# Position of the per-tile `rank` matmuls in the tensor engine's schedule for the adjacency and routing phase

A Trainium2 kernel in raw Bass, reviewed for correctness before it was run.

## The reference

~~~python
import numpy as np
import jax
import jax.numpy as jnp
def _softmax(x, axis=-1):
    return jax.nn.softmax(x, axis=axis)
def _gelu(x):
    return jax.nn.gelu(x, approximate=True)
def _silu(x):
    return jax.nn.silu(x)
def _sigmoid(x):
    return jax.nn.sigmoid(x)
def _layernorm(x, axis=-1, eps=1e-05):
    m = jnp.mean(x, axis=axis, keepdims=True)
    v = jnp.var(x, axis=axis, keepdims=True)
    return (x - m) / jnp.sqrt(v + eps)
def _scatter_add(tgt, idx, src, axis=0):
    return tgt.at[idx].add(src)
def _segment_sum(src, seg, n):
    return jax.ops.segment_sum(src, seg, n)
kernel_name = 'mk_adj_ffn_d1_adj_r2_a0482b'
def setup_inputs(seed: int=0):
    np.random.seed(seed)
    _w = jnp.asarray
    def _rec_inputs():
        import jax
        import jax.numpy as jnp
        _gk = jax.random.key(seed)
        x = -0.0002928 + 1 * jax.random.normal(jax.random.fold_in(_gk, 1), (3327, 256), jnp.float32)
        _a = jax.random.bernoulli(jax.random.fold_in(_gk, 2), 0.00961827, (3327, 3327))
        _a = jnp.logical_or(_a, jnp.eye(3327, dtype=bool))
        _af = _a.astype(jnp.float32)
        _af = _af * jax.random.uniform(jax.random.fold_in(_gk, 3), (3327, 3327), jnp.float32, 0.05, 1)
        adj = _af
        return (x, adj)
    x, adj = _rec_inputs()
    def _L0_gnn_setup():
        import jax, jax.numpy as jnp
        import numpy as np
        N = 4096
        D = 256
        key = jax.random.key(seed)
        k1, k2 = jax.random.split(key)
        inp = jax.random.normal(k1, (N, D), dtype=jnp.float32)
        A = jax.random.uniform(k2, (N, N), dtype=jnp.float32)
        W = jnp.ones((D,), dtype=jnp.float32)
        return {'input': inp, 'A': A, 'W': W}
    _L0_gnn_all = _L0_gnn_setup()
    _L0_gnn_in = {k: v for k, v in _L0_gnn_all.items() if k in ('W',)}
    del _L0_gnn_all
    def _L0_ffn_setup():
        import jax, jax.numpy as jnp
        import numpy as np
        D_MODEL = 256
        HIDDEN = 1024
        N_EXPERTS = 8
        TOP_K = 2
        key = jax.random.key(seed)
        ks = jax.random.split(key, 7)
        B, S = (4, 1024)
        s1 = 1.0 / np.sqrt(D_MODEL)
        s2 = 1.0 / np.sqrt(HIDDEN)
        return {'x': jax.random.normal(ks[0], (B, S, D_MODEL), dtype=jnp.float32), 'W1': jax.random.normal(ks[1], (N_EXPERTS, D_MODEL, HIDDEN), dtype=jnp.float32) * s1, 'b1': jnp.zeros((N_EXPERTS, HIDDEN), dtype=jnp.float32), 'W2': jax.random.normal(ks[2], (N_EXPERTS, HIDDEN, D_MODEL), dtype=jnp.float32) * s2, 'b2': jnp.zeros((N_EXPERTS, D_MODEL), dtype=jnp.float32), 'Wg': jax.random.normal(ks[3], (D_MODEL, N_EXPERTS), dtype=jnp.float32) * s1, 'bg': jnp.zeros((N_EXPERTS,), dtype=jnp.float32)}
    _L0_ffn_all = _L0_ffn_setup()
    _L0_ffn_in = {k: v for k, v in _L0_ffn_all.items() if k in ('W1', 'b1', 'W2', 'b2', 'Wg', 'bg')}
    del _L0_ffn_all
    return {'x': x, 'adj': adj, 'L0_gnn_W': _L0_gnn_in['W'], 'L0_ffn_W1': _L0_ffn_in['W1'], 'L0_ffn_b1': _L0_ffn_in['b1'], 'L0_ffn_W2': _L0_ffn_in['W2'], 'L0_ffn_b2': _L0_ffn_in['b2'], 'L0_ffn_Wg': _L0_ffn_in['Wg'], 'L0_ffn_bg': _L0_ffn_in['bg']}
def reference(x, adj, L0_gnn_W, L0_ffn_W1, L0_ffn_b1, L0_ffn_W2, L0_ffn_b2, L0_ffn_Wg, L0_ffn_bg):
    import jax
    import jax.numpy as jnp
    def _L0_gnn_ref(input, A, W):
        import jax, jax.numpy as jnp
        import numpy as np
        N = 4096
        D = 256
        hidden = input * W
        return A @ hidden
    def _L0_ffn_ref(x, W1, b1, W2, b2, Wg, bg):
        import jax, jax.numpy as jnp
        import numpy as np
        D_MODEL = 256
        HIDDEN = 1024
        N_EXPERTS = 8
        TOP_K = 2
        gate_scores = jnp.einsum('bsd,de->bse', x, Wg) + bg
        topk_scores, topk_idx = jax.lax.top_k(gate_scores, TOP_K)
        topk_weights = jax.nn.softmax(topk_scores, axis=-1)
        h = jax.nn.relu(jnp.einsum('bsd,edh->bseh', x, W1) + b1)
        expert_outputs = jnp.einsum('bseh,ehd->bsed', h, W2) + b2
        topk_out = jnp.take_along_axis(expert_outputs, topk_idx[..., None], axis=-2)
        return jnp.sum(topk_out * topk_weights[..., None], axis=-2)
    x = x + _L0_gnn_ref(_layernorm(x, axis=-1), adj, L0_gnn_W)
    x = x + _L0_ffn_ref(_layernorm(x, axis=-1)[None], L0_ffn_W1, L0_ffn_b1, L0_ffn_W2, L0_ffn_b2, L0_ffn_Wg, L0_ffn_bg)[0]
    return x
_drawn_inputs = setup_inputs
def setup_inputs(seed=0):
    import zlib
    import numpy as np
    out = dict(_drawn_inputs(seed))
    spreads = {'L0_gnn_W': (1.0, 0.2),
     'L0_ffn_b1': (0.0, 0.579),
     'L0_ffn_b2': (0.0, 0.409),
     'L0_ffn_bg': (0.0, 0.1)}
    factors = {}
    for name, (base, spread) in spreads.items():
        noise = np.random.default_rng([zlib.crc32(name.encode()), seed]).standard_normal(out[name].shape)
        drawn = base * np.exp(spread * noise) if base else spread * noise
        out[name] = jnp.asarray(drawn.astype(out[name].dtype))
    for name, factor in factors.items():
        out[name] = (out[name] * factor).astype(out[name].dtype)
    return out
~~~

## The kernel before

This version passed the check below.

Parts that the change does not touch are left out, as marked.

~~~python
import concourse.bass as bass
from concourse import mybir
from contextlib import ExitStack
f32 = mybir.dt.float32
f16 = mybir.dt.float16
bf16 = mybir.dt.bfloat16
i32 = mybir.dt.int32
u32 = mybir.dt.uint32
ALU = mybir.AluOpType
ACT = mybir.ActivationFunctionType
AX = mybir.AxisListType
P = 128
N = 3327
D = 256
H = 1024
E = 8
TOPK = 2
EPS = 1e-5
NT = (N + P - 1) // P
NP = NT * P
LAST = N - (NT - 1) * P
LAST16 = LAST // 16 * 16
KD = D // P
KH = H // P
GROUPS = [(0, 5), (5, 5), (10, 4), (14, 4), (18, 4), (22, 4)]
NG = len(GROUPS)
GW = 5 * P
NBUF = 3
AHEAD = 2
PAIRS = NT // 2
S_ADJ = 2.0 ** 6
S_HID = 2.0 ** 4
S_W = 2.0 ** 8
S_X = 2.0 ** 5
S_H = 2.0 ** 4
NH = 2
S = NH * P
TILES = (TOPK * N + E * (S - 1)) // S
LEAST = (TOPK * N + S - 1) // S
CAP = (N + S - 1) // S * S + S
SPARE = E * CAP
DUMP = SPARE + (TILES - LEAST) * S
XROWS = DUMP + TOPK
C_SLO, C_SHI, C_ELO, C_TOK, XW = D, D + 1, D + 2, D + 3, D + 4
SROWS = NP + S
def gnn_moe(nc, x, adj, gnn_w, w1, b1, w2, b2, wg, bg, out):
    ctx = ExitStack()
    with ctx:
        def sb(name, shape, dt):
            return ctx.enter_context(nc.sbuf_tensor(name, shape, dt))
        def pb(name, shape, dt=f32):
            return ctx.enter_context(nc.psum_tensor(name, shape, dt))
        def sem(name):
            return ctx.enter_context(nc.semaphore(name))
        x_rows = nc.dram_tensor("x_rows", [XROWS, XW], f32, kind="Internal").ap()
        sums = nc.dram_tensor("sums", [SROWS, D], f32, kind="Internal").ap()
# ... lines 57 to 116 left out
        XCUT = [0, 5, 10, 15, 20, NT - 1]
# ... lines 118 to 138 left out
        def need(eng, s, v):
            if not isinstance(v, int) or v > 0:
                eng.wait_ge(s, v)
        def hold(eng):
            eng.nop(nofuse=True)
        HIDDEN_BY = []
# ... lines 145 to 155 left out
        def load_rows(eng, dst, src, i, s):
            if isinstance(i, int) and i == NT - 1:
                eng.dma_start(dst[0:LAST16], src[i * P:i * P + LAST16, :]).then_inc(s, 16)
                eng.dma_start(dst[LAST16:LAST], src[i * P + LAST16:N, :]).then_inc(s, 16)
            else:
                eng.dma_start(dst, src[bass.ds(i * P, P), :]).then_inc(s, 16)
        def two(i):
            return 2 if isinstance(i, int) and i == NT - 1 else 1
        def words(region):
            return region.rearrange("p a b c -> p (a b c)").bitcast(f32)
        KB = KH // 2
# ... lines 167 to 185 left out
        KT = -(-N // S)
# ... lines 187 to 210 left out
        LOOPED = (TILES - 3) // 2
# ... lines 212 to 219 left out
        def there(t):
            return not isinstance(t, int) or 0 <= t < TILES
        with nc.Block() as block:
            @block.sync
            def _(sp):
# ... lines 225 to 241 left out
                def body(r, weights):
                    for s in range(2):
                        i = 2 * r + s
                        need(sp, tposed, NG * (i - 1))
                        load_rows(sp, adj_in[:, s, 0:N], adj, i, adj_ld[s])
                        if not (isinstance(i, int) and i < 2):
                            store_x1(i - 2, s)
                            sp.wait_ge(x1_st[s], 16 * r)
# ... lines 250 to 270 left out
            def _(act):
# ... lines 272 to 289 left out
                def body(r, weights):
                    for s in range(2):
                        i = 2 * r + s
                        for g, (b0, nb) in enumerate(GROUPS):
                            n = NG * i + g
                            if isinstance(i, int) and i == 0:
                                for j in HIDDEN_BY[g]:
                                    hidden_pair(j)
                            act.wait_ge(tposed, n + 1)
                            need(act, mm_done, n - NBUF + 1)
                            nc.scalar.activation(adjT[:, g % NBUF, 0, 0:nb * P], tp[g % 2][:, 0:nb * P],
                                                 ACT.Copy, scale=S_ADJ).then_inc(adj_hi, 1)
                            if g == 2 and not (isinstance(i, int) and i == 0):
                                root(i - 1, 1 - s)
                            if g == 5 and not (isinstance(i, int) and i == 0):
                                gate_in(i - 1)
                            if weights and g in (1, 4):
                                split(r - 1, 2 * s + (g == 4))
                def root(i, s):
# ... lines 309 to 328 left out
            def _(pool):
# ... lines 330 to 377 left out
                def body(r, weights):
                    for s in range(2):
                        i = 2 * r + s
                        for u in ((2 * s, 2 * s + 1) if weights else ()):
# ... lines 382 to 392 left out
                            nc.gpsimd.tensor_tensor(lo, src, hi, ALU.subtract).then_inc(w_lo, 1)
                        if not (isinstance(i, int) and i < 2):
                            dispatch(i - 2, s)
                def dispatch(i, s):
# ... lines 397 to 435 left out
                                             ALU.mult))
                step(nc.vector.tensor_reduce(start_t, cmp_w, axis=AX.X, op=ALU.add))
                step(nc.vector.tensor_tensor(start_t, iota_t[:, :], start_t, ALU.subtract))
                step(nc.vector.tensor_scalar(base_f, e_raw, float(CAP), None, ALU.mult))
                step(nc.vector.scalar_tensor_tensor(base_i[:, :], start_t, float(S), base_f, ALU.mult, ALU.add))
                step(nc.vector.tensor_scalar(e_f[:, :], e_raw, float(E - 1), None, ALU.min))
                step(nc.vector.tensor_copy(e_i[:, :], e_f[:, :]))
            @block.vector
            def _(dve):
                for t in range(NT):
                    if t in XCUT:
                        dve.wait_ge(x_in[XCUT.index(t)], 16 if t < NT - 1 else 32)
                    nc.vector.bn_stats(stats_x[:, t, :], x_all[:, t, :]).then_inc(stats1, 1)
                    if t:
                        dve.wait_ge(stats1, t)
                        nc.vector.bn_aggr(mv_x[:, t - 1, :], stats_x[:, t - 1, :]).then_inc(mv1, 1)
                dve.wait_ge(stats1, NT)
                nc.vector.bn_aggr(mv_x[:, NT - 1, :], stats_x[:, NT - 1, :]).then_inc(mv1, 1)
                dve.wait_ge(sd1, 1)
                nc.vector.reciprocal(rstd_x, sd_x).then_inc(rstd1, 1)
                dve.wait_ge(rstd1, 1)
                nc.vector.scalar_tensor_tensor(shift_x, mv_x[:, :, 0], -1.0, rstd_x, ALU.mult, ALU.mult) \
                    .then_inc(shift1, 1)
                def norm_hidden(j):
                    dve.wait_ge(shift1, 1)
                    need(dve, hid_hi, j - 1)
                    t = 2 * j + 1
                    nc.vector.tensor_scalar(hid32[:, j % 2, 1, :], x_all[:, t, :], rstd_x[:, t:t + 1],
                                            shift_x[:, t:t + 1], ALU.mult, ALU.add).then_inc(norm1b, 1)
                def hidden_pair(j):
                    if j < PAIRS:
                        norm_hidden(j)
                    if j:
                        lo_hidden(dve, j - 1)
                def body(r, weights):
                    for s in range(2):
                        i = 2 * r + s
                        first = isinstance(i, int) and i == 0
                        second = isinstance(i, int) and i < 2
                        for g, (b0, nb) in enumerate(GROUPS):
                            n = NG * i + g
                            if first:
                                for j in HIDDEN_BY[g]:
                                    hidden_pair(j)
                            dve.wait_ge(adj_hi, n + 1)
                            nc.vector.scalar_tensor_tensor(adjT[:, g % NBUF, 1, 0:nb * P], tp[g % 2][:, 0:nb * P],
                                                           S_ADJ, adjT[:, g % NBUF, 0, 0:nb * P], ALU.mult,
                                                           ALU.subtract).then_inc(adj_lo, 1)
                            if g == 0 and not second:
                                choose(i - 2, s)
                            if g == 1 and not first:
                                residual(i - 1, 1 - s, r if s else r - 1)
                            if g == 2 and not second:
                                mark(i - 2, s)
                            if g == 3 and not first:
                                normalise(i - 1, 1 - s, r if s else r - 1)
                            if g == 5 and not second:
                                positions(i - 2, s)
                def residual(i, s, turn):
                    dve.wait_ge(mm_done, NG * (i + 1))
                    dve.wait_ge(xin_ld[s], 16 * turn + 16 * two(i))
                    scale = 1.0 / (S_ADJ * S_HID)
                    nc.vector.scalar_tensor_tensor(xin[:, s, :], acc[s][:, 0, :], scale, xin[:, s, :], ALU.mult,
                                                   ALU.add).then_inc(x1a, 1)
                    dve.wait_ge(x1a, i + 1)
                    nc.vector.scalar_tensor_tensor(xin[:, s, :], acc[s][:, 1, :], scale, xin[:, s, :], ALU.mult,
                                                   ALU.add).then_inc(x1b, 1)
                    dve.wait_ge(x1b, i + 1)
                    nc.vector.bn_stats(stats[:, :], xin[:, s, :]).then_inc(st2, 1)
                    dve.wait_ge(st2, i + 1)
                    hold(dve)
                    nc.vector.bn_aggr(mv[:, :], stats[:, :]).then_inc(mv2, 1)
                def normalise(i, s, turn):
                    dve.wait_ge(sd2, i + 1)
                    nc.vector.reciprocal(rstd[:, :], sd[:, :]).then_inc(rstd2, 1)
                    dve.wait_ge(rstd2, i + 1)
                    need(dve, sent[s], 32 * turn)
                    nc.vector.tensor_scalar(row[:, s, 0:D], xin[:, s, :], mv[:, 0:1], rstd[:, :], ALU.subtract,
                                            ALU.mult).then_inc(norm2, 1)
                    nc.vector.tensor_copy(row[:, s, C_TOK:XW], tok[:, bass.ds(i, 1)]).then_inc(tok_rdy, 1)
                def choose(i, s):
                    dve.wait_ge(gate_done, i + 1)
                    nc.vector.tensor_tensor(score[:, :], scores_ps, bgs[:, :], ALU.add).then_inc(sc_rdy, 1)
                    dve.wait_ge(sc_rdy, i + 1)
                    hold(dve)
                    nc.vector.max(top[:, :], score[:, :]).then_inc(top_rdy, 1)
                    dve.wait_ge(top_rdy, i + 1)
                    nc.vector.tensor_scalar(below[:, :], score[:, :], top[:, 0:1], None, ALU.subtract) \
                        .then_inc(below_rdy, 1)
                    nc.vector.max_index(topix[:, :], top[:, :], score[:, :]).then_inc(ix_rdy, 1)
                    dve.wait_ge(ix_rdy, i + 1)
                    nc.vector.tensor_copy(topf[:, :], topix[:, 0:TOPK]).then_inc(ixf_rdy, 1)
                    dve.wait_ge(ixf_rdy, i + 1)
                    nc.vector.tensor_tensor(row[:, s, C_ELO:C_ELO + 1], topf[:, 0:1], topf[:, 1:2], ALU.min) \
                        .then_inc(e_rdy, 1)
                    nc.vector.tensor_tensor(ehi[:, :], topf[:, 0:1], topf[:, 1:2], ALU.max).then_inc(e_rdy, 1)
                def mark(i, s):
                    dve.wait_ge(e_rdy, 2 * i + 2)
                    for c, which in enumerate((row[:, s, C_ELO:C_ELO + 1], ehi[:, :])):
                        nc.vector.tensor_scalar(hot[:, c, :], iota_e[:, :], which, live[:, bass.ds(i, 1)],
                                                ALU.is_equal, ALU.mult).then_inc(hot_rdy, 1)
                    dve.wait_ge(hot_rdy, 2 * i + 2)
                    nc.vector.tensor_tensor(both[:, :], hot[:, 0, :], hot[:, 1, :], ALU.add).then_inc(both_rdy, 1)
                    dve.wait_ge(below_rdy, i + 1)
                    for c in range(TOPK):
                        nc.vector.scalar_tensor_tensor(junk[:, c, :], hot[:, c, :], 1.0, below[:, :], ALU.mult,
                                                       ALU.mult, accum_out=row[:, s, C_SLO + c:C_SLO + c + 1]) \
                            .then_inc(slo_rdy, 1)
                    dve.wait_ge(both_rdy, i + 1)
                    nc.vector.tensor_tensor(count[:, 1 - s, :], count[:, s, :], both[:, :], ALU.add) \
                        .then_inc(count_rdy, 1)
                def positions(i, s):
                    dve.wait_ge(rank_done, i + 1)
                    nc.vector.tensor_tensor(place[:, :], rank_ps, region[:, :], ALU.add).then_inc(place_rdy, 1)
                    dve.wait_ge(place_rdy, i + 1)
                    for c in range(TOPK):
                        nc.vector.scalar_tensor_tensor(junk[:, c, :], hot[:, c, :], 1.0, place[:, :], ALU.mult,
                                                       ALU.mult, accum_out=posf[:, c:c + 1]).then_inc(posf_rdy, 1)
                    dve.wait_ge(posf_rdy, 2 * i + 2)
                    dve.wait_ge(slo_rdy, 2 * i + 2)
                    dve.wait_ge(tok_rdy, i + 1)
                    nc.vector.tensor_tensor(pos[:, s, :], posf[:, :],
                                            dump[:, bass.ds(i, 1), :].rearrange("p a c -> p (a c)"),
                                            ALU.add).then_inc(pos_rdy, 1)
                dve.wait_ge(const_set, 3)
                dve.wait_ge(const_ld, 64)
                pairs(dve, body)
                choose(NT - 2, 0)
                mark(NT - 2, 0)
                residual(NT - 1, 1, PAIRS - 1)
                normalise(NT - 1, 1, PAIRS - 1)
                positions(NT - 2, 0)
                choose(NT - 1, 1)
                mark(NT - 1, 1)
                positions(NT - 1, 1)
                slot_tables(dve)
            @block.tensor
            def _(pe):
                def turn_adj(i, s, g, r):
                    b0, nb = GROUPS[g]
                    n = NG * i + g
                    if g == 0:
                        pe.wait_ge(adj_ld[s], 16 * r + 16 * two(i))
                    need(pe, adj_lo, n - 1)
                    for b in range(nb):
                        last = nc.tensor.transpose(tp[g % 2][:, b * P:(b + 1) * P],
                                                   adj_in[:, s, (b0 + b) * P:(b0 + b + 1) * P], ident[:, :])
                    last.then_inc(tposed, 1)
                def product(i, s, g):
                    b0, nb = GROUPS[g]
                    pe.wait_ge(adj_lo, NG * i + g + 1)
                    if isinstance(i, int) and i == 0:
                        pe.wait_ge(hid_lo, (b0 + nb + 1) // 2)
                    if g == 0:
                        need(pe, x1b, i - 1)
                    for b in range(nb):
                        blk = b0 + b
                        nc.tensor.matmul(acc[s][:, :, :], adjT[:, g % NBUF, 0, b * P:(b + 1) * P],
                                         hid[:, blk, :, :], start=(blk == 0), stop=False, skip_group_check=True)
                        last = nc.tensor.matmul(acc[s][:, 1, :], adjT[:, g % NBUF, 1, b * P:(b + 1) * P],
                                                hid[:, blk, 0, :], start=False, stop=(blk == NT - 1),
                                                skip_group_check=True)
                    last.then_inc(mm_done, 1)
                def turn_norm(i, s):
                    pe.wait_ge(norm2, i + 1)
                    need(pe, nT_rdy, i)
                    for k in range(KD):
                        last = nc.tensor.transpose(small[:, k * P:(k + 1) * P], row[:, s, k * P:(k + 1) * P],
                                                   ident[:, :])
                    last.then_inc(nT_done, 1)
                def gate(i):
                    pe.wait_ge(nT_rdy, i + 1)
                    need(pe, sc_rdy, i)
                    need(pe, place_rdy, i)
                    for k in range(KD):
                        last = nc.tensor.matmul(scores_ps, x1T[:, k, :], wgs[:, k, :], start=(k == 0),
                                                stop=(k == KD - 1))
                    last.then_inc(gate_done, 1)
                def rank(i, s):
                    pe.wait_ge(both_rdy, i + 1)
                    need(pe, count_rdy, i)
                    need(pe, place_rdy, i)
                    nc.tensor.matmul(rank_ps, before[:, :], both[:, :], start=True, stop=False)
                    nc.tensor.matmul(rank_ps, ones[:, :], count[:, s, :], start=False, stop=True) \
                        .then_inc(rank_done, 1)
                def body(r, weights):
                    for s in range(2):
                        i = 2 * r + s
                        first = isinstance(i, int) and i == 0
                        final = isinstance(i, int) and i == NT - 1
                        for g in range(NG):
                            if g + AHEAD < NG:
                                turn_adj(i, s, g + AHEAD, r)
                            elif not final:
                                turn_adj(i + 1, 1 - s, g + AHEAD - NG, r + s)
                            if not first:
                                if g == 4:
                                    turn_norm(i - 1, 1 - s)
                                if g == 5:
                                    gate(i - 1)
                            if g == 4 and not (isinstance(i, int) and i < 2):
                                rank(i - 2, s)
                            product(i, s, g)
                pe.wait_ge(const_set, 3)
                pe.wait_ge(const_ld, 64)
                for g in range(AHEAD):
                    turn_adj(0, 0, g, 0)
                body(0, False)
                with pe.Fori(1, PAIRS - 1) as r:
                    body(r, False)
                body(PAIRS - 1, False)
                rank(NT - 2, 0)
                turn_norm(NT - 1, 1)
                gate(NT - 1)
                rank(NT - 1, 1)
                pe.wait_ge(place_rdy, NT)
                nc.tensor.matmul(total_ps, ones[:, :], count[:, NT % 2, :], start=True, stop=True) \
                    .then_inc(total_done, 1)
        with nc.Block() as block:
            @block.sync
            def _(sp):
                def load_b2(t, s):
                    need(sp, yb_rdy, NH * (t - 1))
                    hold(sp)
                    e = sp.value_load(e_i[0:1, bass.ds(t, 1)], min_val=0, max_val=E - 1)
                    sp.dma_start(b2t[:, s, :], b2[bass.ds(e, 1), :].to_broadcast((P, D))).then_inc(b2_ld[s], 16)
                def body(t, s, q):
                    need(sp, xT_done, t - 1)
                    need(sp, meta_rdy, t - 1)
                    r0 = sp.value_load(base_i[0:1, bass.ds(t, 1)], min_val=0, max_val=XROWS - TOPK - S)
                    sp.dma_start(xr[:, s, :, :], x_rows[bass.ds(r0, S), :].rearrange("(h p) w -> p h w", p=P)) \
                        .then_inc(xr_ld[s], 16)
                    if there(t - 1):
                        load_b2(t - 1, 1 - s)
                tiles(sp, body)
                load_b2(TILES - 1, (TILES - 1) % 2)
                sp.wait_ge(z_st, 16 * NH * TILES)
                sp.dma_start(out[0:N16, :], sums[0:N16, :]).then_inc(out_st, 16)
                sp.dma_start(out[N16:N, :], sums[N16:N, :]).then_inc(out_st, 16)
                sp.wait_ge(out_st, 32)
            @block.scalar
            def _(act):
                act.wait_ge(b1_done, 1)
                nc.scalar.activation(b1t[:, :], b1_ps, ACT.Copy, scale=S_H).then_inc(b1_rdy, 1)
                def x_hi(t, s):
                    act.wait_ge(xT_done, t + 1)
                    need(act, h_done, KB * (t - 1))
                    nc.scalar.activation(xT[:, s, 0, :, :], xT_ps, ACT.Copy, scale=S_X).then_inc(xT_hi, 1)
                def hidden_hi(t, s):
                    for a in range(KB):
                        act.wait_ge(h32_rdy, KB * t + a + 1)
                        need(act, y_done, NH * (t - 1))
                        nc.scalar.activation(hsp[:, s, 0, 2 * a:2 * a + 2, :], h32[:, a % 2, :, :], ACT.Relu) \
                            .then_inc(h_hi, 1)
                def copy_meta(t, s):
                    need(act, zi_rdy, t - 1)
                    need(act, high_rdy, t - 1)
                    nc.scalar.activation(meta[:, s, :, :], xr[:, s, :, D:XW], ACT.Copy).then_inc(meta_rdy, 1)
                def exps(t, s):
                    need(act, ssum_rdy, t - 1)
                    need(act, wn_rdy, t - 1)
                    act.wait_ge(meta_rdy, t + 1)
                    nc.scalar.activation(sexp[:, s, :, :], meta[:, s, :, 0:TOPK], ACT.Exp).then_inc(sexp_rdy, 1)
                def weigh(t, s):
                    for h in range(NH):
                        act.wait_ge(yb_rdy, NH * t + h + 1)
                        act.wait_ge(wt_rdy, t + 1)
                        need(act, z_st, 16 * (NH * (t - 2) + h + 1))
                        nc.scalar.activation(yrow[:, s, h, :], ysum[:, h, :], ACT.Copy, scale=wt[:, s, h:h + 1]) \
                            .then_inc(y_rdy, 1)
                def body(t, s, q):
                    if there(t - 1):
                        weigh(t - 1, 1 - s)
                    if there(t + 2):
                        x_hi(t + 2, s)
                        copy_meta(t + 2, s)
                    if there(t + 1):
                        exps(t + 1, 1 - s)
                        hidden_hi(t + 1, 1 - s)
                for t in range(2):
                    x_hi(t, t)
                    copy_meta(t, t)
                exps(0, 0)
                hidden_hi(0, 0)
                tiles(act, body)
                weigh(TILES - 1, (TILES - 1) % 2)
            @block.gpsimd
            def _(pool):
                def gate_weights(t, s):
                    pool.wait_ge(meta_rdy, t + 1)
                    need(pool, z_st, 16 * NH * (t - 1))
                    hold(pool)
                    nc.gpsimd.tensor_copy(zi[:, s, :], meta[:, s, :, C_TOK - D]).then_inc(zi_rdy, 1)
                    pool.wait_ge(sexp_rdy, t + 1)
                    nc.gpsimd.tensor_tensor(wd[:, s, :], sexp[:, s, :, 1], sexp[:, s, :, 0], ALU.subtract) \
                        .then_inc(wd_rdy, 1)
                    nc.gpsimd.tensor_tensor(ssum[:, s, :], sexp[:, s, :, 1], sexp[:, s, :, 0], ALU.add) \
                        .then_inc(ssum_rdy, 1)
                    pool.wait_ge(wd_rdy, t + 1)
                    pool.wait_ge(high_rdy, t + 1)
                    nc.gpsimd.tensor_tensor(wf[:, s, :], wd[:, s, :], high[:, s, :], ALU.mult).then_inc(wf_rdy, 1)
                    pool.wait_ge(wf_rdy, t + 1)
                    need(pool, wt_rdy, t - 1)
                    nc.gpsimd.tensor_tensor(wn[:, s, :], wf[:, s, :], sexp[:, s, :, 0], ALU.add).then_inc(wn_rdy, 1)
                def scatter(t, s):
                    for h in range(NH):
                        pool.wait_ge(y_rdy, NH * t + h + 1)
                        need(pool, z_st, 16 * (NH * t + h))
                        hold(pool)
                        nc.gpsimd.indirect_dma_start(
                            out=sums, out_offset=bass.IndirectOffsetOnAxis(ap=zi[:, s, h:h + 1].bitcast(u32), axis=0),
                            in_=yrow[:, s, h, :], in_offset=None, compute_op=ALU.add).then_inc(z_st, 16)
                def body(t, s, q):
                    if there(t - 1):
                        scatter(t - 1, 1 - s)
                    if there(t + 1):
                        gate_weights(t + 1, 1 - s)
                gate_weights(0, 0)
                tiles(pool, body)
                scatter(TILES - 1, (TILES - 1) % 2)
            @block.vector
            def _(dve):
                def x_lo(t, s):
                    dve.wait_ge(xT_hi, t + 1)
                    nc.vector.scalar_tensor_tensor(xT[:, s, 1, :, :], xT_ps, S_X, xT[:, s, 0, :, :], ALU.mult,
                                                   ALU.subtract).then_inc(xT_lo, 1)
                def which(t, s):
                    dve.wait_ge(meta_rdy, t + 1)
                    need(dve, wf_rdy, t - 1)
                    nc.vector.tensor_scalar(high[:, s, :], meta[:, s, :, C_ELO - D], e_f[:, bass.ds(t, 1)], None,
                                            ALU.is_lt).then_inc(high_rdy, 1)
                def hidden(t, s):
                    e = dve.value_load(e_i[0:1, bass.ds(t, 1)], min_val=0, max_val=E - 1)
                    def bias(a):
                        dve.wait_ge(h_done, KB * t + a + 1)
                        need(dve, h_lo, KB * t + a - 1)
                        nc.vector.scalar_tensor_tensor(
                            h32[:, a % 2, :, :], h_ps[a], S_H / (S_X * S_W),
                            b1t[:, bass.ds(e * KH + 2 * a, 2)].rearrange("p (c z) -> p c z", z=1)
                            .to_broadcast((P, 2, S)), ALU.mult, ALU.add).then_inc(h32_rdy, 1)
                    def low(a):
                        dve.wait_ge(h_hi, KB * t + a + 1)
                        nc.vector.scalar_tensor_tensor(
                            hsp[:, s, 1, 2 * a:2 * a + 2, :], h32[:, a % 2, :, :], 0.0,
                            hsp[:, s, 0, 2 * a:2 * a + 2, :], ALU.max, ALU.subtract).then_inc(h_lo, 1)
                    for a in range(KB):
                        bias(a)
                        if a:
                            low(a - 1)
                    low(KB - 1)
                def weights(t, s):
                    dve.wait_ge(ssum_rdy, t + 1)
                    nc.vector.reciprocal(srec[:, s, :], ssum[:, s, :]).then_inc(srec_rdy, 1)
                    dve.wait_ge(srec_rdy, t + 1)
                    dve.wait_ge(wn_rdy, t + 1)
                    need(dve, y_rdy, NH * (t - 1))
                    nc.vector.tensor_tensor(wt[:, s, :], wn[:, s, :], srec[:, s, :], ALU.mult).then_inc(wt_rdy, 1)
                def result(t, s, q):
                    dve.wait_ge(b2_ld[s], 16 * (q + 1))
                    for h in range(NH):
                        dve.wait_ge(y_done, NH * t + h + 1)
                        need(dve, y_rdy, NH * (t - 1) + h + 1)
                        nc.vector.scalar_tensor_tensor(ysum[:, h, :], acc[h][:, 0, :], 1.0 / (S_H * S_W),
                                                       b2t[:, s, :], ALU.mult, ALU.add).then_inc(ya_rdy, 1)
                        dve.wait_ge(ya_rdy, NH * t + h + 1)
                        nc.vector.scalar_tensor_tensor(ysum[:, h, :], acc[h][:, 1, :], 1.0 / (S_H * S_W),
                                                       ysum[:, h, :], ALU.mult, ALU.add).then_inc(yb_rdy, 1)
                def body(t, s, q):
                    if there(t - 1):
                        result(t - 1, 1 - s, q + s - 1)
                        weights(t - 1, 1 - s)
                    if there(t + 2):
                        x_lo(t + 2, s)
                    if there(t + 1):
                        hidden(t + 1, 1 - s)
                        which(t + 1, 1 - s)
                x_lo(0, 0)
                x_lo(1, 1)
                dve.wait_ge(b1_rdy, 1)
                hidden(0, 0)
                which(0, 0)
                tiles(dve, body)
                last = TILES - 1
                result(last, last % 2, last // 2)
                weights(last, last % 2)
            @block.tensor
            def _(pe):
                nc.tensor.transpose(b1_ps, b1r[:, :], ident[0:E * KH, 0:E * KH]).then_inc(b1_done, 1)
                def turn(t, s, q):
                    pe.wait_ge(xr_ld[s], 16 * (q + 1))
                    need(pe, xT_lo, t)
                    for k in range(KD):
                        for h in range(NH):
                            last = nc.tensor.transpose(xT_ps[:, k, h * P:(h + 1) * P],
                                                       xr[:, s, h, k * P:(k + 1) * P], ident[:, :])
                    last.then_inc(xT_done, 1)
                def up(t, s):
                    e = pe.value_load(e_i[0:1, bass.ds(t, 1)], min_val=0, max_val=E - 1)
                    pe.wait_ge(xT_lo, t + 1)
                    for c in range(KH):
                        if c % 2 == 0:
                            need(pe, h32_rdy, KB * (t - 1) + c // 2 + 1)
                        for k in range(KD):
                            for n, (wv, xv) in enumerate(((0, 0), (0, 1), (1, 0))):
                                w = w1s[:, bass.ds(e, 1), wv, k, c * P:(c + 1) * P].rearrange("p a n -> p (a n)")
                                last = nc.tensor.matmul(h_ps[c // 2][:, c % 2, :], w, xT[:, s, xv, k, :],
                                                        start=(k == 0 and n == 0), stop=(k == KD - 1 and n == 2))
                        if c % 2:
                            last.then_inc(h_done, 1)
# ... lines 845 to 871 left out
_INS = ["x", "adj", "L0_gnn_W", "L0_ffn_W1", "L0_ffn_b1", "L0_ffn_W2", "L0_ffn_b2", "L0_ffn_Wg", "L0_ffn_bg"]
_OUTS = [((N, D), "float32")]
def kernel(**inputs):
# ... lines 875 to 880 left out
    for name in _INS:
        a = _np.ascontiguousarray(inputs[name])
        arrays[f"in_{name}_dram"] = a
        args.append(nc.dram_tensor(f"in_{name}_dram", a.shape, _mybir.dt.from_np(a.dtype), kind="ExternalInput").ap())
    for i, (shape, dtype) in enumerate(_OUTS):
        dt = _mybir.dt.from_np(_np.dtype(dtype))
        args.append(nc.dram_tensor(f"out_{i}_dram", shape, dt, kind="ExternalOutput").ap())
# ... lines 888 to 891 left out
~~~

## The change

The change moves the two small matmuls that rank each token within its expert from transpose group 4 to group 5 of each adjacency row block. They are then issued with the gate matmuls instead of sharing group 4 with `turn_norm`. Group 4 gets a lighter tensor queue, and `both` and `count` from the vector engine have one more group of slack before they are needed. The arithmetic and the other engines' code are unchanged.

~~~diff
--- before.py
+++ after.py
@@ -632,9 +632,9 @@
                                 if g == 4:
                                     turn_norm(i - 1, 1 - s)
                                 if g == 5:
                                     gate(i - 1)
-                            if g == 4 and not (isinstance(i, int) and i < 2):
+                            if g == 5 and not (isinstance(i, int) and i < 2):
                                 rank(i - 2, s)
                             product(i, s, g)
                 pe.wait_ge(const_set, 3)
                 pe.wait_ge(const_ld, 64)
~~~

## The check

The check is the build for the chip, then a run in the instruction-level simulator with its race detector on. The run must end, and the outputs must be finite and agree with the reference within bounds. The ways it can end:

A. it passes
B. a data race: two accesses to the same memory (SBUF, PSUM or DRAM) that nothing orders, a PSUM bank conflict among them
C. a semaphore race: a wait that different increments can meet, or an increment or clear that is not ordered with a wait and can change what the wait sees
D. deadlock or hang: instructions wait on each other for ever, whether the build finds the cycle, the simulator stops, or the run times out
E. NaN or inf turns up in an output or on the way
F. wrong values: finite, but they differ from the reference by more than the check allows
G. a read of memory that was never written or still holds another tile's data, or an access out of bounds
H. the build refuses the kernel: no space, an operand or instruction that the hardware rules do not allow, or a check of the builder such as low-precision accumulation
I. the chip stops the program with an error

## The review, before the run

The diff changes only tensor-engine program order. Operands, shapes, dtypes, PSUM regions and numerics are as in the version that passed. What matters is whether every wait on that engine is still met by something that can run before it.

**Order inside one trip.** At `g == 5` the tensor engine now issues `turn_adj(i + 1, ..., 1)`, then `gate(i - 1)`, then `rank(i - 2, s)`, then `product(i, s, 5)`. Before, `rank(i - 2, s)` ran at `g == 4`, one group ahead of `gate(i - 1)`. So the change swaps `rank(i-2)` and `gate(i-1)`.

**Waits in `gate`.** `gate(j)` holds `need(pe, nT_rdy...)`-style guards: `pe.wait_ge(nT_rdy, j + 1)`, `need(pe, sc_rdy, j)` and `need(pe, place_rdy, j)`. For j = i-1 the last one asks for `place_rdy >= i-1`. Only `positions` is shown to increment `place_rdy`, once per tile, so this means `positions(0)` to `positions(i-2)` have all passed their read of `rank_ps`.

**Waits in `positions`.** `positions(i-2)` on the vector engine opens with `dve.wait_ge(rank_done, i + 1)` in its own index, so it needs `rank_done >= i-1`. That increment comes from `rank(i-2)`, which now stands behind `gate(i-1)` in the same in-order tensor stream.

**With numbers.**
- i = 0: no gate and no rank.
- i = 1: `gate(0)` asks for `place_rdy >= 0`, which `need` skips, and there is no rank. This passes.
- i = 2 (first `Fori` trip, r = 1, s = 0): `gate(1)` asks for `place_rdy >= 1`. No `rank` has run, so `rank_done` is 0.
- The vector engine reaches `positions(0, 0)` at g = 5 and waits for `rank_done >= 1`. `rank(0, 0)` is the next call after `gate(1)` on the tensor engine.
- The two engines wait on each other.

**Is there another way out?** Neither `place_rdy` nor `rank_done` has another producer in the shown code. The final `pe.wait_ge(place_rdy, NT)` agrees with exactly one increment per tile. The index `i` is a loop expression in the `Fori`, so `need` always emits the wait. The tail issues `rank(NT - 2, 0)` before `gate(NT - 1)`, which is the order the guards require and which the loop body no longer follows.

**Does the stall really arrive at i = 2?**
- `nT_rdy >= 2` follows from `turn_norm(1)` at g = 4 and the scalar engine's `gate_in(1)`.
- `sc_rdy >= 1` follows from `choose(0)` at g = 0, fed by `gate(0)` at i = 1.
- The vector engine gets through `adj_lo` for n = 17: `adj_hi` needs `tposed >= 18`, issued at g = 3, and `mm_done >= 15`, while 17 are done by then.

So both engines reach the crossed waits. The scalar engine then runs on to n = 20 and stops at `tposed >= 21`. The pool's `dispatch(0)` has no positions to send.

**Other hazards checked.**
- `both`: `rank` still waits `both_rdy`, and the next `mark` comes after `positions` in vector order, hence after `rank_done`. Safe.
- `count`: `need(pe, count_rdy, i)` is unchanged. Safe.
- `scores_ps` / `rank_ps`: the `place_rdy` guard in `gate` presumably exists because the two share PSUM space. Their declarations are not shown. It still protects them, but can no longer be satisfied.
- `tp`, `adjT`, `acc`: the `adj_lo`, `mm_done` and `x1b` waits are untouched.
- The second block (experts) is untouched and never reached.

Least trust: `need(pe, place_rdy, i)` in `gate`, now ahead of the `rank` that feeds it.

Chances: A 2%, B 1%, C 1%, D 94%, E 0.3%, F 0.7%, G 0.3%, H 0.4%, I 0.3%.

Forecast: D

## The result

The version deadlocked.

~~~text
DeadlockException: Deadlock detected!
simulate(): machine quiescent with 16 timeline(s) still parked — deadlock:
  core 0 I-1298: parked on SemWait { wait: SyncWait { sync_type: semaphore, id: 150, ant_name: Some("rank_done"), wait_mode: sem_ge_imm, wait_value: Some(1), wait_reg: None }, receive_overhead_ns: 7 }
  core 0 I-1300: parked on DeviceAcquire { device: Engine { engine: DVE, component: WAIT_STAGE }, role: OTHER, parts: DeviceParts { mask: 65535, mode: 0 } }
  core 0 I-1301: parked on DeviceAcquire { device: Engine { engine: DVE, component: WAIT_STAGE }, role: OTHER, parts: DeviceParts { mask: 65535, mode: 0 } }
  core 0 I-1304: parked on DeviceAcquire { device: Engine { engine: DVE, component: WAIT_STAGE }, role: OTHER, parts: DeviceParts { mask: 65535, mode: 0 } }
  core 0 I-2341: parked on DeviceAcquire { device: Engine { engine: PE, component: WAIT_STAGE }, role: OTHER, parts: DeviceParts { mask: 65535, mode: 0 } }
  core 0 I-2341: parked on SemWait { wait: SyncWait { sync_type: semaphore, id: 151, ant_name: Some("place_rdy"), wait_mode: sem_ge_reg, wait_value: None, wait_reg: Some("PE_tmp_2237") }, receive_overhead_ns: 29 }
  core 0 I-2342: parked on DeviceAcquire { device: Engine { engine: PE, component: WAIT_STAGE }, role: OTHER, parts: DeviceParts { mask: 65535, mode: 0 } }
  core 0 I-2345: parked on DeviceAcquire { device: Engine { engine: PE, component: WAIT_STAGE }, role: OTHER, parts: DeviceParts { mask: 65535, mode: 0 } }
  core 0 I-446: parked on SemWait { wait: SyncWait { sync_type: semaphore, id: 121, ant_name: Some("tposed"), wait_mode: sem_ge_imm, wait_value: Some(21), wait_reg: None }, receive_overhead_ns: 4 }
  core 0 I-7661: parked on SemWait { wait: SyncWait { sync_type: semaphore, id: 130, ant_name: Some("x1b"), wait_mode: sem_ge_reg, wait_value: None, wait_reg: Some("SP_tmp_97") }, receive_overhead_ns: 0 }
  core 0 I-875: parked on SemWait { wait: SyncWait { sync_type: semaphore, id: 153, ant_name: Some("pos_rdy"), wait_mode: sem_ge_imm, wait_value: Some(1), wait_reg: None }, receive_overhead_ns: 8 }
  Core 0: DVE waits for PE, PE waits for DVE.
  The program has branches, so an instruction said to be still to come may never run.
  Core 0: DVE is stuck at I-1298 (TensorTensor, kernel.py:549): rank_done (Sem150) is 0 and must be >= 1. PE I-2349 (Matmult, kernel.py:619) would add 1, but comes 5 instructions after I-2341, where PE is stuck; 5 more instructions would add to it.
[cut]
~~~

## The repair

A later version passed the same check. Against the failing version:

~~~diff
--- before.py
+++ after.py
@@ -479,34 +479,38 @@
                                     hidden_pair(j)
                             dve.wait_ge(adj_hi, n + 1)
                             nc.vector.scalar_tensor_tensor(adjT[:, g % NBUF, 1, 0:nb * P], tp[g % 2][:, 0:nb * P],
                                                            S_ADJ, adjT[:, g % NBUF, 0, 0:nb * P], ALU.mult,
                                                            ALU.subtract).then_inc(adj_lo, 1)
                             if g == 0 and not second:
                                 choose(i - 2, s)
                             if g == 1 and not first:
                                 residual(i - 1, 1 - s, r if s else r - 1)
+                            if g == 1 and not first:
+                                statistics(i - 1, 1 - s)
                             if g == 2 and not second:
                                 mark(i - 2, s)
                             if g == 3 and not first:
                                 normalise(i - 1, 1 - s, r if s else r - 1)
-                            if g == 5 and not second:
+                            if g == 4 and not second:
                                 positions(i - 2, s)
                 def residual(i, s, turn):
                     dve.wait_ge(mm_done, NG * (i + 1))
                     dve.wait_ge(xin_ld[s], 16 * turn + 16 * two(i))
                     scale = 1.0 / (S_ADJ * S_HID)
                     nc.vector.scalar_tensor_tensor(xin[:, s, :], acc[s][:, 0, :], scale, xin[:, s, :], ALU.mult,
                                                    ALU.add).then_inc(x1a, 1)
                     dve.wait_ge(x1a, i + 1)
                     nc.vector.scalar_tensor_tensor(xin[:, s, :], acc[s][:, 1, :], scale, xin[:, s, :], ALU.mult,
                                                    ALU.add).then_inc(x1b, 1)
+                def statistics(i, s):
                     dve.wait_ge(x1b, i + 1)
+                    hold(dve)
                     nc.vector.bn_stats(stats[:, :], xin[:, s, :]).then_inc(st2, 1)
                     dve.wait_ge(st2, i + 1)
                     hold(dve)
                     nc.vector.bn_aggr(mv[:, :], stats[:, :]).then_inc(mv2, 1)
                 def normalise(i, s, turn):
                     dve.wait_ge(sd2, i + 1)
                     nc.vector.reciprocal(rstd[:, :], sd[:, :]).then_inc(rstd2, 1)
                     dve.wait_ge(rstd2, i + 1)
                     need(dve, sent[s], 32 * turn)
@@ -557,18 +561,19 @@
                     nc.vector.tensor_tensor(pos[:, s, :], posf[:, :],
                                             dump[:, bass.ds(i, 1), :].rearrange("p a c -> p (a c)"),
                                             ALU.add).then_inc(pos_rdy, 1)
                 dve.wait_ge(const_set, 3)
                 dve.wait_ge(const_ld, 64)
                 pairs(dve, body)
                 choose(NT - 2, 0)
                 mark(NT - 2, 0)
                 residual(NT - 1, 1, PAIRS - 1)
+                statistics(NT - 1, 1)
                 normalise(NT - 1, 1, PAIRS - 1)
                 positions(NT - 2, 0)
                 choose(NT - 1, 1)
                 mark(NT - 1, 1)
                 positions(NT - 1, 1)
                 slot_tables(dve)
             @block.tensor
             def _(pe):
                 def turn_adj(i, s, g, r):
@@ -627,19 +632,19 @@
                             if g + AHEAD < NG:
                                 turn_adj(i, s, g + AHEAD, r)
                             elif not final:
                                 turn_adj(i + 1, 1 - s, g + AHEAD - NG, r + s)
                             if not first:
                                 if g == 4:
                                     turn_norm(i - 1, 1 - s)
                                 if g == 5:
                                     gate(i - 1)
-                            if g == 5 and not (isinstance(i, int) and i < 2):
+                            if g == 4 and not (isinstance(i, int) and i < 2):
                                 rank(i - 2, s)
                             product(i, s, g)
                 pe.wait_ge(const_set, 3)
                 pe.wait_ge(const_ld, 64)
                 for g in range(AHEAD):
                     turn_adj(0, 0, g, 0)
                 body(0, False)
                 with pe.Fori(1, PAIRS - 1) as r:
                     body(r, False)
~~~

## Which parts matter

Each of these was run through the same check:

- only the part of the repair at lines 492 to 492 (from `if g == 5 and not second:`) of the failing version: deadlocked, as before
- only the part of the repair at lines 503 to 504 (from `dve.wait_ge(x1b, i + 1)`) of the failing version: deadlocked, as before
- only the part of the repair at lines 636 to 636 (from `if g == 5 and not (isinstance(i, int) and i < 2):`) of the failing version: passed the check

## Why

**Lines at fault.** The change turned `if g == 4 and not (isinstance(i, int) and i < 2):` into `if g == 5 and not (isinstance(i, int) and i < 2):`. The call under it, `rank(i - 2, s)`, stands after the `gate(i - 1)` branch in the loop body. At group 4 `rank` ran a whole group before `gate`. At group 5 it runs directly behind it.

**Code order of the two engines, at tile i.**
- Tensor engine, g = 5: `turn_adj(i + 1, ...)`, then `gate(i - 1)` with `need(pe, place_rdy, i)` for its own tile, then `rank(i - 2, s)`, whose second matmul carries `.then_inc(rank_done, 1)`.
- Vector engine, g = 5: `positions(i - 2, s)`, which begins with `dve.wait_ge(rank_done, i + 1)` for its own tile. Its first instruction then carries `.then_inc(place_rdy, 1)`.

So the tensor engine holds `rank_done` behind a wait on `place_rdy`, and the vector engine holds `place_rdy` behind a wait on `rank_done`.

**Numbers.** Tiles 0 and 1 issue no `rank`, and `gate(0)` at i = 1 asks for `place_rdy >= 0`, which `need` skips. At i = 2, the first half of the first `Fori` trip, `gate(1)` asks for `place_rdy >= 1`. No `rank` has been issued yet, so `rank_done` is 0. `positions(0)` asks for `rank_done >= 1`.

The tool reports exactly this: "rank_done (Sem150) is 0 and must be >= 1", with the supplying `Matmult` "5 instructions after I-2341, where PE is stuck". I-2341 is parked on `place_rdy`. Its threshold sits in a register and is not printed; the value 1 comes from the count above.

The wait on `tposed` at 21 follows. The last transpose issued before the stuck `gate` is n = 19, which brings `tposed` to 20. The waits on `x1b` and `pos_rdy` fit engines stalled downstream.

**The repair.** The line back at `g == 4` is the cure, and the runs decide it. Line 636 alone passed the check; with it the program is the earlier passing kernel again. For its own waits `rank(i-2)` then needs only `both_rdy`, `count_rdy` and `place_rdy >= i-2`. The vector engine supplies these no later than `mark` at g = 2 of the same tile. The increment of `rank_done` therefore no longer stands behind the `place_rdy` wait in `gate(i-1)`. The cycle is gone; no check has been weakened.

**Unrelated lines.** Moving `positions` to `g == 4` alone deadlocked as before. It moves the vector engine's wait earlier and leaves `rank` behind `gate`. The part at lines 503 to 504, where the repair adds a `hold` before `bn_stats`, alone also deadlocked. It touches neither semaphore of the cycle.

**Not settled.** Calling `rank` before `gate` inside group 5 should also break the cycle by the same count (not run). Dropping the `place_rdy` guard from `gate` is also not run. The PSUM declarations are left out above, so what that guard protects cannot be confirmed.

## On a chip

Yes, the kernel would hang on a chip as well. By the Trainium skill's "Debugging Trainium Hangs", an unsatisfiable set of semaphore waits is a usual cause of a hang. Its TensorE page says matmuls keep program order and only weight loads are pulled ahead, so the `rank` matmul cannot overtake the stuck `gate`; no chip run is shown.

## The review in hindsight

The review was right. The deciding step was to read the new order inside group 5, "So the change swaps `rank(i-2)` and `gate(i-1)`", and then to follow the `place_rdy` guard of `gate` back to `positions` and from there to `rank_done`.

It placed the first failure at i = 2 with both thresholds. It also checked that both engines actually reach the crossed waits. Its forecast that the scalar engine would stop at `tposed >= 21` matches the tool's list of parked instructions.

One small flaw: it speaks of "`need(pe, nT_rdy...)`-style guards" in `gate`, while the code has `pe.wait_ge(nT_rdy, i + 1)` there. Nothing in the argument depends on that.

## What to carry to other kernels

When a call moves within one engine's program order, list the calls it now stands behind and every wait inside them. For each wait, trace the producer back and check that it does not itself need the moved call's increment. Count the first trip on which the guards become active: here tiles 0 and 1 were harmless and the stall came at tile 2. Moving the consumer on the other engine does not break such a cycle when that call itself waits first and then carries the increment, as `positions` does; the run that moved only `positions` still deadlocked.
